# A change to a kernel

A Trainium2 kernel in Tile for eight cores. Each change is traced through the code before it is run; then its result is given, and at the end why.

## The inputs

From the reference program:

~~~python
kernel_name = 'mk_early_fusion_d1_tok_img768_r4_f15a4a'
~~~

The reference program's inputs, by name, type and shape, before any split over the cores:

~~~text
x: bfloat16 [64, 3, 224, 224]
txt: bfloat16 [64, 128, 192]
L0_tok_ln_gamma: bfloat16 [3840]
L0_tok_ln_beta: bfloat16 [3840]
L0_tok_W: bfloat16 [3840, 192]
L0_tok_b: bfloat16 [192]
L0_attn_norm_scale: bfloat16 [192]
L0_attn_norm_bias: bfloat16 [192]
L0_attn_W_attn: bfloat16 [192, 576]
L0_attn_b_attn: bfloat16 [576]
L0_attn_W_proj: bfloat16 [192, 192]
L0_attn_b_proj: bfloat16 [192]
L0_attn_sinks: bfloat16 [12]
L0_attn_rezero: bfloat16 [1]
L0_ffn_slots: bfloat16 [64, 192]
L0_ffn_scale: bfloat16 [64]
L0_ffn_fc1_weight: bfloat16 [64, 192, 768]
L0_ffn_fc1_bias: bfloat16 [64, 768]
L0_ffn_fc2_weight: bfloat16 [64, 768, 192]
L0_ffn_fc2_bias: bfloat16 [64, 192]
L0_ffn_norm_weight: bfloat16 [192]
~~~

## The kernel

This version passes the check below.

~~~python
import numpy as np
import ml_dtypes
import concourse.bass as bass
import concourse.tile as tile
from concourse import mybir
from concourse.libnrt import PhysicalAddress, get_dma_mask_from_physical, logical_to_physical_core_id
F32 = mybir.dt.float32
BF = mybir.dt.bfloat16
AF = mybir.ActivationFunctionType
OP = mybir.AluOpType
AX = mybir.AxisListType
GROUPS = [list(range(8))]
ALL = ("core_a", "core_b", "hbm")
T = 324
NB = 8
HB = 4
LMAX = 1e37
EPS = 1e-5
Q = 128
TP = 384
SHIFT = 112.0 * float(np.log(2.0))
def input_shard_spec():
    return {
        "x": (ALL, None, None, None),
        "txt": (ALL, None, None),
        "L0_ffn_fc1_weight": (ALL, None, None),
        "L0_ffn_fc1_bias": (ALL, None),
        "L0_ffn_fc2_weight": (ALL, None, None),
        "L0_ffn_fc2_bias": (ALL, None),
    }
def _consts():
    eye = np.eye(128, dtype=np.float32)
    s1 = np.zeros((128, 128), np.float32)
    s2 = s1.copy(); s3 = s1.copy(); s3x = s1.copy(); s4 = s1.copy(); s4x = s1.copy()
    zl = np.zeros((128, 184), np.float32); zr = zl.copy()
    zt = np.zeros((128, 176), np.float32); zb = zt.copy()
    for a in range(8):
        for w in range(16):
            p = a * 16 + w
            if w >= 1: s1[p, p - 1] = 1
            if w <= 14: s2[p, p + 1] = 1
            if a >= 1: s3[p, p - 16] = 1
            else: s3x[p, 7 * 16 + w] = 1
            if a <= 6: s4[p, p + 16] = 1
            else: s4x[p, w] = 1
        zl[a * 16, 88 + a] = 1
        zr[a * 16 + 15, 88 + a] = 1
    for w in range(16):
        zt[w, 80 + w] = 1
        zb[112 + w, 80 + w] = 1
    dup = np.zeros((128, 128), np.float32)
    for h in range(4):
        for i in range(16):
            for a in (0, 16):
                for c in (0, 16):
                    dup[h * 32 + a + i, h * 32 + c + i] = 1
    sel = np.zeros((128, 128), np.float32)
    for j in range(60):
        sel[j, 68 + j] = 1
    irow = np.zeros((128, 204), np.float32)
    irow[0, 16::17] = 2.0 ** -112
    cnt = np.zeros((128, 8), np.float32)
    for c in range(3):
        for f in range(2):
            cnt[:, c * 2 + f] = (eye + s1 + s2 + s3 + s4 + (s4x if f else s3x)).sum(0)
            o = c * 16 + f * 8
            cnt[:96, 6] += (zl[:, 88 - o:184 - o] + zr[:, 40 - o:136 - o]).sum(0)
        o = c * 16
        cnt[:96, 7] += (zt[:, 80 - o:176 - o] + zb[:, 32 - o:128 - o]).sum(0)
    cb = np.concatenate([eye, s1, s2, s3, s3x, s4, s4x, dup, zl, zr, zt, zb, sel, irow, np.zeros((128, 128), np.float32), cnt], 1).astype(ml_dtypes.bfloat16)
    fr = 1.0 / 10000.0 ** (np.arange(0, 16, 2, dtype=np.float32) / 16)
    ang = np.outer(fr, np.arange(T, dtype=np.float32))
    c, s = np.repeat(np.cos(ang), 2, 0), np.repeat(np.sin(ang), 2, 0)
    tab = np.tile(np.concatenate([c, s], 0), (4, 1)).astype(np.float32)
    hm = np.ones((128, 2), np.float32)
    for b in range(8):
        hm[b * 14, 0] = 0
        hm[b * 14 + 13, 1] = 0
    return cb, np.concatenate([tab, hm, cnt], 1)
def kernel(tc, ins, outs):
    nc = tc.nc
    out = outs[0]
    ins = {k: v[tuple(slice(None) for _ in v.shape)] for k, v in ins.items()}
    pe, ve, sc, gp, sy = nc.tensor, nc.vector, nc.scalar, nc.gpsimd, nc.sync
    cb_np, tab_np = _consts()
    cb_d = nc.inline_tensor(cb_np, name="cb")
    tab_d = nc.inline_tensor(tab_np, name="tab")
    pers = tc.sbuf_pool(name="pers", bufs=1)
    wk = tc.sbuf_pool(name="wk", bufs=2)
    ps = tc.psum_pool(name="ps", bufs=3)
    p0 = tc.sbuf_pool(name="p0", bufs=1)
    with pers as P1, wk as W:
        sc.preload_act_table_set("natural_log_exp_and_others")
        P0 = p0.__enter__()
        PS = ps.__enter__()
        def pm(shape, dt=F32, tag="m"):
            return PS.tile(shape, dt, name=tag, tag=tag)
        x = ins["x"]
        wr = P0.tile([128, 2, 15, 192], BF, name="wr")
        gam = P1.tile([128, 2, 15], BF, name="gam")
        bet = P1.tile([128, 2, 15], BF, name="bet")
        cb = P1.tile([128, cb_np.shape[1]], BF, name="cbt")
        xr = P0.tile([112, 3, 16, 224], BF, name="xr")
        tb = P0.tile([112, 2, 3, 224], BF, name="tb")
        gp.memset(tb[:], 0.0)
        sy.dma_start(out=gam[:], in_=ins["L0_tok_ln_gamma"].rearrange("(f p k) -> p f k", f=2, k=15))
        wrd = ins["L0_tok_W"].rearrange("(f p k) d -> p f k d", f=2, k=15)
        for f in range(2):
            (sy, sc)[f].dma_start(out=wr[:, f], in_=wrd[:, f])
        for b in range(NB):
            (sy, sc)[b % 2].dma_start(out=xr[b * 14:(b + 1) * 14].rearrange("p c r w -> p c (r w)"),
                                      in_=x[b].rearrange("c (h r) w -> h c (r w)", r=16))
        sy.dma_start(out=cb[:], in_=cb_d[:, :])
        sc.dma_start(out=tb[1:112, 0], in_=xr[0:111, :, 15, :])
        sc.dma_start(out=tb[0:111, 1], in_=xr[1:112, :, 0, :])
        eye = cb[:, 0:128]
        S1, S2, S3, S3X, S4, S4X, DUP = [cb[:, 128 * i:128 * (i + 1)] for i in range(1, 8)]
        ZL, ZR = cb[:, 1024:1208], cb[:, 1208:1392]
        ZT, ZB = cb[:, 1392:1568], cb[:, 1568:1744]
        SEL, IROW, ZERO, wcnt = cb[:, 1744:1872], cb[:, 1872:2076], cb[:, 2076:2204], cb[:, 2204:2212]
        tabh = P1.tile([128, T + 10], F32, name="tabt")
        sy.dma_start(out=tabh[:], in_=tab_d[:, :])
        tab = tabh[:, 0:T]
        sy.dma_start(out=bet[:], in_=ins["L0_tok_ln_beta"].rearrange("(f p k) -> p f k", f=2, k=15))
        tokb = P1.tile([1, 192], BF, name="tokb")
        sy.dma_start(out=tokb[:], in_=ins["L0_tok_b"].unsqueeze(0))
        txa = P1.tile([128, NB, 194], BF, name="txa")
        gp.memset(txa[:], 0.0)
        txb = P0.tile([68, NB, 192], BF, name="txb")
        sc.dma_start(out=txa[0:60, :, 0:192], in_=ins["txt"][:, 0:60, :].rearrange("b t d -> t b d"))
        sc.dma_start(out=txb[:], in_=ins["txt"][:, 60:128, :].rearrange("b t d -> t b d"))
        wa1 = P0.tile([128, 576], BF, name="wa1")
        wa2 = P0.tile([128, 576], BF, name="wa2")
        gp.memset(wa2[:], 0.0)
        sy.dma_start(out=wa1[:], in_=ins["L0_attn_W_attn"][0:128, :])
        sy.dma_start(out=wa2[64:128, :], in_=ins["L0_attn_W_attn"][128:192, :])
        sy.dma_start(out=wa2[0:1, :], in_=ins["L0_attn_b_attn"].unsqueeze(0))
        col = P1.tile([128, 4], BF, name="col")
        gp.memset(col[:], 0.0)
        gp.memset(col[0:1, 3:4], 1.0)
        for j, k in ((0, "L0_attn_norm_scale"), (2, "L0_attn_norm_bias")):
            v = ins[k].unsqueeze(1)
            sc.dma_start(out=col[:, j:j + 1], in_=v[0:128, :])
            sc.dma_start(out=col[64:128, j + 1:j + 2], in_=v[128:192, :])
        wp1r = P0.tile([128, 192], BF, name="wp1r")
        wp2r = P0.tile([128, 192], BF, name="wp2r")
        bpr = P0.tile([128, 192], BF, name="bpr")
        gp.memset(wp2r[0:64], 0.0)
        sy.dma_start(out=wp1r[:], in_=ins["L0_attn_W_proj"][0:128, :])
        sy.dma_start(out=wp2r[64:128, :], in_=ins["L0_attn_W_proj"][128:192, :])
        sy.dma_start(out=bpr[:], in_=ins["L0_attn_b_proj"].unsqueeze(0).broadcast_to((128, 192)))
        rz = P1.tile([128, 1], BF, name="rz")
        sc.dma_start(out=rz[:], in_=ins["L0_attn_rezero"].unsqueeze(0).broadcast_to((128, 1)))
        slr = P0.tile([64, 192], BF, name="slr")
        sc.dma_start(out=slr[:], in_=ins["L0_ffn_slots"][:, :])
        ssc = P1.tile([64, 1], BF, name="ssc")
        sc.dma_start(out=ssc[:], in_=ins["L0_ffn_scale"].unsqueeze(1))
        nwb = P1.tile([128, 192], BF, name="nwb")
        sy.dma_start(out=nwb[:], in_=ins["L0_ffn_norm_weight"].unsqueeze(0).broadcast_to((128, 192)))
        snk = P1.tile([128, 12], BF, name="snk")
        sy.dma_start(out=snk[:], in_=ins["L0_attn_sinks"].unsqueeze(0).broadcast_to((128, 12)))
        gw = P0.tile([128, 30, 192], BF, name="gw")
        ve.tensor_tensor(out=gw[:, :, 0:192], in0=wr[:].rearrange("p f k d -> p (f k) d"),
                         in1=gam[:].rearrange("p f k -> p (f k)").unsqueeze(2).broadcast_to((128, 30, 192)), op=OP.mult)
        ones = P1.tile([128, 128], BF, name="ones")
        gp.memset(ones[:], 1.0)
        onesf = P1.tile([1, 128], F32, name="onesf")
        gp.memset(onesf[:], 1.0)
        cm = pm([128, 192])
        for i in range(30):
            pe.matmul(cm[:], lhsT=ones[:], rhs=gw[:, i, :], start=(i == 0), stop=(i == 29))
        cmn = P1.tile([128, 192], F32, name="cmn")
        ve.tensor_scalar(out=cmn[:], in0=cm[:], scalar1=-1.0 / 3840, scalar2=None, op0=OP.mult)
        br = pm([1, 192])
        for i in range(30):
            pe.matmul(br[:], lhsT=bet[:].rearrange("p f k -> p (f k)")[:, i:i + 1],
                      rhs=wr[:].rearrange("p f k d -> p (f k) d")[:, i, :], start=(i == 0), stop=(i == 29))
        brs = P1.tile([1, 192], F32, name="brs")
        ve.tensor_tensor(out=brs[:], in0=br[:], in1=tokb[:], op=OP.add)
        gp.memset(onesf[:, 68:128], 0.0)
        brow = P1.tile([Q, 2, 192], F32, name="brow")
        for i in range(2):
            brb = pm([Q, 192])
            pe.matmul(brb[:], lhsT=(onesf[:, 0:1].broadcast_to((1, Q)) if i == 0 else onesf[:, 0:Q]), rhs=brs[:], start=True, stop=True)
            ve.tensor_copy(out=brow[:, i, :], in_=brb[:])
        weff = P1.tile([128, 8, 194], BF, name="weff")
        gp.memset(weff[:], 0.0)
        gp.tensor_copy(out=weff[:, :, 192], in_=wcnt)
        def g_(f, k):
            return gw[:, f * 15 + k, :]
        def fin_w(psw, g, n):
            ve.scalar_tensor_tensor(out=weff[:n, g, 0:192], in0=cmn[:n, 0:192], scalar=tabh[:n, T + 2 + g:T + 3 + g],
                                    in1=psw[:n, 0:192], op0=OP.mult, op1=OP.add)
        for f in range(2):
            for c in range(3):
                psw = pm([128, 192])
                mats = [(eye, f, c), (S1, f, 3 + c), (S2, f, 6 + c), (S3, f, 9 + c), (S4, f, 12 + c)]
                mats.append((S3X, 1, 9 + c) if f == 0 else (S4X, 0, 12 + c))
                for i, (m, ff, k) in enumerate(mats):
                    pe.matmul(psw[:], lhsT=m, rhs=g_(ff, k), start=(i == 0), stop=(i == 5))
                fin_w(psw, c * 2 + f, 128)
        for g in (6, 7):
            psw = pm([128, 192])
            if g == 6:
                mats = [(ZL[:, 88 - o:184 - o], f, 3 + c) for c in range(3) for f in range(2) for o in (c * 16 + f * 8,)]
                mats += [(ZR[:, 88 - o:184 - o], f, 6 + c) for c in range(3) for f in range(2) for o in (48 + c * 16 + f * 8,)]
            else:
                mats = [(ZT[:, 80 - o:176 - o], 0, 9 + c) for c in range(3) for o in (c * 16,)]
                mats += [(ZB[:, 80 - o:176 - o], 1, 12 + c) for c in range(3) for o in (48 + c * 16,)]
            for i, (m, f, k) in enumerate(mats):
                pe.matmul(psw[:96, :], lhsT=m, rhs=g_(f, k), start=(i == 0), stop=(i == len(mats) - 1))
            fin_w(psw, g, 96)
        XT = P1.tile([128, 8, NB, 196], BF, name="XT")
        psq = PS.tile([128, 16], F32, name="y", tag="y", bufs=1)
        rows = xr[:].rearrange("p c r w -> p (c r) w")
        for g in range(8):
            n = 128 if g < 6 else 96
            xg = P0.tile([112, 14, 128], BF, name="xg", bufs=3)
            if g < 6:
                c, f = g // 2, g % 2
                (ve, gp)[f].tensor_copy(out=xg[:].rearrange("p w (r q) -> p w r q", q=16),
                                        in_=xr[:, c, f * 8:f * 8 + 8, :].rearrange("p r (w q) -> p w r q", q=16))
            elif g == 6:
                gp.memset(xg[:, 0, 0:48], 0.0)
                gp.memset(xg[:, 13, 48:96], 0.0)
                ve.tensor_copy(out=xg[:, 1:14, 0:48], in_=rows[:, :, 15:208:16].rearrange("p r w -> p w r"))
                ve.tensor_copy(out=xg[:, 0:13, 48:96], in_=rows[:, :, 16:224:16].rearrange("p r w -> p w r"))
            else:
                for r in range(2):
                    (ve, gp)[r].tensor_scalar(out=xg[:, :, 48 * r:48 + 48 * r].rearrange("p w (c q) -> p w c q", q=16),
                                              in0=tb[:, r].rearrange("p c (w q) -> p w c q", q=16),
                                              scalar1=tabh[:112, T + r:T + r + 1], scalar2=None, op0=OP.mult)
            tp = [PS.tile([128, 1024], BF, name="s", tag="s", bufs=4) for j in range(2)]
            for w in range(14):
                pe.transpose(tp[w // 7][:n, (w % 7) * 112:(w % 7) * 112 + 112], xg[:, w, 0:n], eye[:112, :112])
            xq = P0.tile([128, NB, 196], BF, name="xq", bufs=2)
            for j in range(2):
                srcp = tp[j][:n, 0:784].rearrange("p (w b h) -> p b h w", w=7, b=8)
                (ve.tensor_copy, sc.copy)[j](out=XT[:n, g].rearrange("p b (h w) -> p b h w", w=14)[:, :, :, j * 7:j * 7 + 7], in_=srcp)
                sc.activation(out=xq[:n].rearrange("p b (h w) -> p b h w", w=14)[:, :, :, j * 7:j * 7 + 7], in_=srcp, func=AF.Square)
            for b in range(NB):
                for i in range(2):
                    t0, tn = ((0, 128), (128, 68))[i]
                    pe.matmul(psq[:tn, b * 2 + i:b * 2 + i + 1], lhsT=xq[:n, b, t0:t0 + tn], rhs=wcnt[:n, g:g + 1],
                              start=(g == 0 and b == 0 and i == 0), stop=(g == 7 and b == 7 and i == 1), skip_group_check=True)
        ssq = P1.tile([128, 16], F32, name="ssq")
        ve.memset(ssq[:], 1.0 - EPS)
        ve.tensor_scalar(out=ssq[:, 0:16:2], in0=psq[:, 0:16:2], scalar1=1.0 / 3840, scalar2=None, op0=OP.mult)
        ve.tensor_scalar(out=ssq[:68, 1:16:2], in0=psq[:68, 1:16:2], scalar1=1.0 / 3840, scalar2=None, op0=OP.mult)
        nscol = P1.tile([128, 2], F32, name="nscol")
        ve.tensor_copy(out=nscol[:], in_=col[:, 0:2])
        wsc = []
        wraw = []
        for ci, (wa, kn, kr) in enumerate(((wa1, 128, 128), (wa2, 128, 128))):
            raw = P0.tile([kr, 24, 32], BF, name="raw%d" % ci)
            qk = wa[:, 0:384].rearrange("p (h i) -> p h i", i=16)
            ve.tensor_copy(out=raw[:, :, 0:16], in_=qk)
            ve.tensor_scalar(out=raw[:, :, 16:32:2], in0=qk[:, :, 1:16:2], scalar1=-1.0, scalar2=None, op0=OP.mult)
            ve.tensor_copy(out=raw[:, :, 17:32:2], in_=qk[:, :, 0:16:2])
            s = P1.tile([128, 24 * 32], BF, name="ws%d" % ci)
            rf = raw[:].rearrange("p h i -> p (h i)")
            gp.tensor_scalar(out=s[:kn, 0:384], in0=rf[:kn, 0:384], scalar1=nscol[:kn, ci:ci + 1], scalar2=0.25, op0=OP.mult, op1=OP.mult)
            gp.tensor_scalar(out=s[:kn, 384:768], in0=rf[:kn, 384:768], scalar1=nscol[:kn, ci:ci + 1], scalar2=None, op0=OP.mult)
            wsc.append(s)
            wraw.append(rf)
        qkb = P1.tile([128, 6], F32, name="qkb")
        pb = pm([128, 6])
        for i in range(6):
            pe.matmul(pb[:, i:i + 1], lhsT=wraw[0][:, i * 128:(i + 1) * 128], rhs=col[:, 2:3], start=True, stop=False)
            pe.matmul(pb[:, i:i + 1], lhsT=wraw[1][:, i * 128:(i + 1) * 128], rhs=col[:, 3:4], start=False, stop=True)
        ve.tensor_scalar(out=qkb[:, 0:3], in0=pb[:, 0:3], scalar1=0.25, scalar2=None, op0=OP.mult)
        ve.tensor_copy(out=qkb[:, 3:6], in_=pb[:, 3:6])
        wv1 = P1.tile([128, 192], BF, name="wv1")
        wv2 = P1.tile([128, 192], BF, name="wv2")
        gp.tensor_scalar(out=wv1[:], in0=wa1[:, 384:576], scalar1=nscol[:, 0:1], scalar2=None, op0=OP.mult)
        gp.tensor_scalar(out=wv2[:], in0=wa2[:, 384:576], scalar1=nscol[:, 1:2], scalar2=None, op0=OP.mult)
        pv = pm([128, 192])
        pe.matmul(pv[:], lhsT=col[:, 2:3].broadcast_to((128, 128)), rhs=wa1[:, 384:576], start=True, stop=False)
        pe.matmul(pv[:], lhsT=col[:, 3:4].broadcast_to((128, 128)), rhs=wa2[:, 384:576], start=False, stop=True)
        bv = P1.tile([128, 192], F32, name="bv")
        ve.tensor_copy(out=bv[:], in_=pv[:])
        rzf = P1.tile([128, 1], F32, name="rzf")
        ve.tensor_copy(out=rzf[:], in_=rz[:])
        wp1 = P1.tile([128, 192], BF, name="wp1")
        wp2 = P1.tile([128, 192], BF, name="wp2")
        bpb = P1.tile([128, 192], F32, name="bpb")
        gp.tensor_scalar(out=bpb[:], in0=bpr[:], scalar1=rzf[:, 0:1], scalar2=None, op0=OP.mult)
        gp.tensor_scalar(out=wp1[:], in0=wp1r[:], scalar1=rzf[:, 0:1], scalar2=None, op0=OP.mult)
        gp.tensor_scalar(out=wp2[:], in0=wp2r[:], scalar1=rzf[:, 0:1], scalar2=None, op0=OP.mult)
        ngc = P1.tile([128, 12], F32, name="ngc")
        ve.tensor_scalar(out=ngc[:], in0=snk[:], scalar1=-1.0, scalar2=-SHIFT, op0=OP.mult, op1=OP.add)
        sst = P1.tile([64, 4], F32, name="sst")
        sq = P0.tile([64, 192], F32, name="sqs")
        sc.activation(out=sq[:], in_=slr[:], func=AF.Square, accum_out=sst[:, 0:1])
        ve.tensor_scalar(out=sst[:, 1:2], in0=sst[:, 0:1], scalar1=1e-10, scalar2=None, op0=OP.max)
        sc.activation(out=sst[:, 2:3], in_=sst[:, 1:2], func=AF.Ln)
        sc.activation(out=sst[:, 3:4], in_=sst[:, 2:3], func=AF.Exp, scale=-0.5)
        ve.tensor_tensor(out=sst[:, 0:1], in0=sst[:, 3:4], in1=ssc[:], op=OP.mult)
        sln = P0.tile([64, 192], BF, name="sln")
        ve.tensor_scalar(out=sln[:], in0=slr[:], scalar1=sst[:, 0:1], scalar2=None, op0=OP.mult)
        slp = pm([128, 128], BF)
        pe.transpose(slp[:, 0:64], sln[:, 0:128], eye[:64, :64])
        pe.transpose(slp[:, 64:128], sln[:, 64:192], eye[:64, :64])
        slT = P1.tile([128, 2, 128], BF, name="slT")
        gp.memset(slT[:], 0.0)
        ve.tensor_copy(out=slT[:, 0, 0:64], in_=slp[:, 0:64])
        ve.tensor_copy(out=slT[64:128, 1, 0:64], in_=slp[64:128, 64:128])
        h2 = P1.tile([Q, NB, 3, 192], F32, name="h2")
        gp.memset(h2[:, :, 2, :], 0.0)
        gp.tensor_copy(out=h2[0:68, :, 2, :], in_=txb[:])
        p0.__exit__(None, None, None)
        p2 = tc.sbuf_pool(name="p2", bufs=1)
        P2 = p2.__enter__()
        f1a = P2.tile([128, 8, 768], BF, name="f1a")
        f1b = P2.tile([65, 8, 768], BF, name="f1b")
        f2 = P2.tile([128, 8, 6, 192], BF, name="f2")
        b2 = P2.tile([32, 8, 192], BF, name="b2")
        sy.dma_start(out=f1a[:], in_=ins["L0_ffn_fc1_weight"][:, 0:128, :].rearrange("s i o -> i s o"))
        sy.dma_start(out=f1b[0:64], in_=ins["L0_ffn_fc1_weight"][:, 128:192, :].rearrange("s i o -> i s o"))
        sy.dma_start(out=f1b[64:65], in_=ins["L0_ffn_fc1_bias"].unsqueeze(0))
        sy.dma_start(out=f2[:], in_=ins["L0_ffn_fc2_weight"].rearrange("s (p k) d -> p s k d", p=128))
        sy.dma_start(out=b2[:], in_=ins["L0_ffn_fc2_bias"].unsqueeze(0).broadcast_to((32, 8, 192)))
        NZ = 2
        Vt = [P1.tile([Q, 3, 12, 17], BF, name="Vt%d" % i) for i in range(NZ)]
        KRt = [[P1.tile([Q, TP], BF, name="KR%d_%d" % (i, g)) for g in range(3)] for i in range(NZ)]
        PAt = [P1.tile([Q, 4, TP], BF, name="PA%d" % i) for i in range(2)]
        PBt = [P1.tile([Q, 4, T], BF, name="PB%d" % i) for i in range(2)]
        Edt = [P1.tile([Q, TP], BF, name="Ed%d" % i) for i in range(2)]
        for i in range(NZ):
            gp.memset(Vt[i][:, :, :, 16:17], 1.0)
            for g in range(3):
                gp.memset(KRt[i][g][:, T:TP], 0.0)
        for i in range(2):
            gp.memset(PAt[i][:, :, T:TP], 0.0)
            gp.memset(PBt[i][:, :, 264:T], 0.0)
            gp.memset(Edt[i][:, T:TP], 0.0)
        yin = [P1.tile([64, HB, 192], BF, name="yin%d" % i) for i in range(2)]
        EcT = P1.tile([64, NB, TP], BF, name="EcT")
        rcs = P1.tile([Q, NB, 3], F32, name="rcs")
        Lall = P1.tile([Q, NB, 3, 12], F32, name="Lall")
        live = {}
        def rsqrt_ln(dst, src, tmp):
            sc.activation(out=tmp, in_=src, func=AF.Ln)
            sc.activation(out=dst, in_=tmp, func=AF.Exp, scale=-0.5)
        def tpose(tp, src, c):
            for i in range(3):
                pe.transpose(tp[:, c * TP + i * Q:c * TP + (i + 1) * Q], src[:, i, c * 64:c * 64 + 128], eye)
        def tevac(eng, tp, c, nm):
            d = W.tile([128, TP], BF, name=nm, bufs=2)
            (sc.copy if eng is sc else eng.tensor_copy)(out=d[:], in_=tp[:, c * TP:(c + 1) * TP])
            return d
        def embed(b, qt="qa", qn=6):
            pt = pm([Q, 2, 256])
            st = W.tile([Q, 2, 8], F32, name="st")
            mv = W.tile([Q, 3, 8], F32, name="mv")
            bs = W.tile([Q, 3, 6], F32, name="bs")
            for i in range(2):
                t0, tn = i * Q, (Q, 68)[i]
                if i == 1:
                    pe.matmul(pt[:, 1, 0:193], lhsT=SEL, rhs=txa[:, b, 0:193], start=True, stop=False, skip_group_check=True)
                for g in range(8):
                    n = 128 if g < 6 else 96
                    pe.matmul(pt[:tn, i, 0:193], lhsT=XT[:n, g, b, t0:t0 + tn], rhs=weff[:n, g, 0:193],
                              start=(g == 0 and i == 0), stop=(g == 7 and i == 0), skip_group_check=True)
                    if g == 3:
                        yield
                if i == 1:
                    pe.matmul(pt[:, 1, 0:193], lhsT=ZERO, rhs=cb[:, 0:193], start=False, stop=True, skip_group_check=True)
                yield
            ve.bn_stats(out=bs[:, 2, :], in_=h2[:, b, 2, :])
            ve.bn_aggr(out=mv[:, 2, 0:2], in_=bs[:, 2, :])
            ve.tensor_scalar(out=st[:, :, 0], in0=pt[:, :, 192], scalar1=1.0 / 3840, scalar2=None, op0=OP.mult)
            ve.tensor_tensor(out=st[:, :, 2], in0=st[:, :, 0], in1=st[:, :, 0], op=OP.mult)
            ve.scalar_tensor_tensor(out=st[:, :, 3], in0=ssq[:Q, 2 * b:2 * b + 2], scalar=EPS, in1=st[:, :, 2], op0=OP.add, op1=OP.subtract)
            yield
            sc.activation(out=st[:, :, 4], in_=st[:, :, 3], func=AF.Ln)
            sc.activation(out=st[:, :, 5], in_=st[:, :, 4], func=AF.Exp, scale=-0.5)
            yield
            for i in range(2):
                ve.scalar_tensor_tensor(out=h2[:, b, i, :], in0=pt[:, i, 0:192], scalar=st[:, i, 5:6],
                                        in1=brow[:, i, :], op0=OP.mult, op1=OP.add)
            yield
            for i in range(2):
                ve.bn_stats(out=bs[:, i, :], in_=h2[:, b, i, :])
            for i in range(2):
                ve.bn_aggr(out=mv[:, i, 0:2], in_=bs[:, i, :])
            ve.tensor_scalar(out=mv[:, :, 2], in0=mv[:, :, 1], scalar1=EPS, scalar2=None, op0=OP.add)
            yield
            sc.activation(out=mv[:, :, 3], in_=mv[:, :, 2], func=AF.Ln)
            sc.activation(out=mv[:, :, 4], in_=mv[:, :, 3], func=AF.Exp, scale=-0.5)
            yield
            z = W.tile([Q, 3, 192], BF, name="z")
            for i in range(3):
                ve.tensor_scalar(out=z[:, i, :], in0=h2[:, b, i, :], scalar1=mv[:, i, 0:1], scalar2=mv[:, i, 4:5],
                                                     op0=OP.subtract, op1=OP.mult)
            yield
            tp = pm([128, 1024], BF)
            tpose(tp, z, 0)
            yield
            tpose(tp, z, 1)
            z1 = tevac(sc, tp, 0, "zT1")
            yield
            z2 = tevac(ve, tp, 1, "zT2")
            yield
            QA, KR, V = [], KRt[b % NZ], Vt[b % NZ]
            live[b] = (QA, KR, V)
            ps_ = {}
            def hb(i):
                gp.tensor_tensor(out=h2[:, b, i], in0=h2[:, b, i], in1=bpb[:], op=OP.add)
            def qk(n):
                p = pm([128, T])
                o = n[0] * 384 + n[1] * 128
                pe.matmul(p[:], lhsT=wsc[0][:, o:o + 128], rhs=z1[:, 0:T], start=True, stop=False)
                pe.matmul(p[:], lhsT=wsc[1][:, o:o + 128], rhs=z2[:, 0:T], start=False, stop=True)
                ps_[n] = p
            def rope(n):
                t = W.tile([128, T], BF, name=qt if n[0] == 0 else "ka", bufs=qn if n[0] == 0 else 3)
                ve.scalar_tensor_tensor(out=t[:], in0=ps_.pop(n)[:], scalar=qkb[:, n[0] * 3 + n[1]:n[0] * 3 + n[1] + 1], in1=tab, op0=OP.add, op1=OP.mult)
                if n[0] == 0:
                    QA.append(t)
                else:
                    ps_["ka", n[1]] = t
            def dup(g):
                p = pm([128, T])
                pe.matmul(p[:], lhsT=DUP, rhs=ps_.pop(("ka", g))[:], start=True, stop=True)
                ps_["pd"] = p
            def kr(g):
                sc.copy(out=KR[g][:, 0:T], in_=ps_.pop("pd")[:])
            def vm(i):
                p = pm([Q, 192])
                pe.matmul(p[:], lhsT=z1[:, i * Q:(i + 1) * Q], rhs=wv1[:], start=True, stop=False)
                pe.matmul(p[:], lhsT=z2[:, i * Q:(i + 1) * Q], rhs=wv2[:], start=False, stop=True)
                ps_["v"] = p
            def vev(i):
                ve.tensor_tensor(out=V[:, i, :, 0:16], in0=ps_.pop("v")[:].rearrange("p (h i) -> p h i", i=16),
                                 in1=bv[:].rearrange("p (h i) -> p h i", i=16), op=OP.add)
            qk((0, 0))
            yield
            rope((0, 0))
            qk((1, 0))
            yield
            for g in range(3):
                rope((1, g))
                if g < 2:
                    qk((0, g + 1))
                else:
                    vm(0)
                yield
                if g < 2:
                    rope((0, g + 1))
                else:
                    vev(0)
                dup(g)
                yield
                kr(g)
                hb(g)
                if g < 2:
                    qk((1, g + 1))
                else:
                    vm(1)
                yield
            vev(1)
            vm(2)
            yield
            vev(2)
            yield
        def post(b):
            y = yy[b]
            tp = pm([128, 1024], BF)
            tpose(tp, y, 0)
            yield
            tpose(tp, y, 1)
            y1_ = tevac(ve, tp, 0, "yT1")
            yield
            y2_ = tevac(sc, tp, 1, "yT2")
            yield
            bs2 = W.tile([Q, 3, 6], F32, name="bs2")
            ms = W.tile([Q, 8, 3], F32, name="ms")
            pp = None
            for i in range(4):
                if i:
                    ve.tensor_tensor(out=h2[:, b, i - 1, :], in0=pp[:], in1=h2[:, b, i - 1, :], op=OP.add)
                if i < 3:
                    pp = pm([Q, 192])
                    pe.matmul(pp[:], lhsT=y1_[:, i * Q:(i + 1) * Q], rhs=wp1[:], start=True, stop=False)
                    pe.matmul(pp[:], lhsT=y2_[:, i * Q:(i + 1) * Q], rhs=wp2[:], start=False, stop=True)
                if i:
                    ve.bn_stats(out=bs2[:, i - 1, :], in_=h2[:, b, i - 1, :])
                yield
            for i in range(3):
                ve.bn_aggr(out=ms[:, 0:2, i], in_=bs2[:, i, :])
            u = W.tile([Q, 3, 192], F32, name="u")
            uq = W.tile([Q, 192], BF, name="uq")
            yield
            for i in range(3):
                ve.scalar_tensor_tensor(out=u[:, i, :], in0=h2[:, b, i, :], scalar=ms[:, 0, i:i + 1], in1=nwb[:Q], op0=OP.subtract, op1=OP.mult)
            ve.tensor_scalar(out=ms[:, 2, :], in0=ms[:, 1, :], scalar1=1.0 + EPS, scalar2=EPS * EPS, op0=OP.mult, op1=OP.add)
            yield
            for i in range(3):
                sc.activation(out=uq[:], in_=u[:, i, :], func=AF.Square, accum_out=ms[:, 3, i:i + 1])
            yield
            ve.tensor_scalar(out=ms[:, 3, :], in0=ms[:, 3, :], scalar1=1e-30, scalar2=None, op0=OP.max)
            sc.activation(out=ms[:, 4:6, :], in_=ms[:, 2:4, :], func=AF.Ln)
            yield
            ve.tensor_tensor(out=ms[:, 6, :], in0=ms[:, 5, :], in1=ms[:, 4, :], op=OP.subtract)
            ve.tensor_scalar(out=ms[:, 6, :], in0=ms[:, 6, :], scalar1=float(np.log(1e-10)), scalar2=None, op0=OP.max)
            ve.tensor_tensor(out=ms[:, 7, :], in0=ms[:, 6, :], in1=ms[:, 4, :], op=OP.add)
            sc.activation(out=ms[:, 4, :], in_=ms[:, 7, :], func=AF.Exp, scale=-0.5)
            sc.activation(out=ms[:, 5, :], in_=ms[:, 6, :], func=AF.Exp, scale=0.5)
            yield
            tk = W.tile([Q, 3, 192], BF, name="tk")
            for i in range(3):
                ve.tensor_scalar(out=tk[:, i, :], in0=u[:, i, :], scalar1=ms[:, 4, i:i + 1], scalar2=None, op0=OP.mult)
            yield
            tp = pm([128, 1024], BF)
            tpose(tp, tk, 0)
            yield
            tpose(tp, tk, 1)
            tT1 = tevac(sc, tp, 0, "tT1")
            yield
            tT2 = tevac(ve, tp, 1, "tT2")
            yield
            ld = pm([Q, T])
            pe.matmul(ld[:], lhsT=slT[:, 0, :], rhs=tT1[:, 0:T], start=True, stop=False)
            pe.matmul(ld[:], lhsT=slT[:, 1, :], rhs=tT2[:, 0:T], start=False, stop=True)
            yield
            dm = W.tile([Q, 4], F32, name="dm")
            ve.tensor_reduce(out=dm[:, 0:1], in_=ld[:], axis=AX.X, op=OP.max, negate=True)
            yield
            Ed = Edt[b % 2]
            sc.activation(out=Ed[:, 0:T], in_=ld[:], func=AF.Exp, bias=dm[:, 0:1], accum_out=dm[:, 1:2])
            lc = pm([Q, 3, 64])
            for i in range(3):
                pe.matmul(lc[:, i, :], lhsT=tT1[:, i * Q:(i + 1) * Q], rhs=slT[:, 0, 0:64], start=True, stop=False)
                pe.matmul(lc[:, i, :], lhsT=tT2[:, i * Q:(i + 1) * Q], rhs=slT[:, 1, 0:64], start=False, stop=True)
            yield
            cmx = W.tile([Q, 3], F32, name="cmx")
            Ec = W.tile([Q, 3, 64], BF, name="Ec")
            ve.tensor_reduce(out=cmx[:], in_=lc[:], axis=AX.X, op=OP.max, negate=True)
            ve.reciprocal(out=dm[:, 2:3], in_=dm[:, 1:2])
            yield
            for i in range(3):
                sc.activation(out=Ec[:, i, :], in_=lc[:, i, :], func=AF.Exp, bias=cmx[:, i:i + 1], accum_out=rcs[:, b, i:i + 1])
            tpd = pm([128, 1024], BF)
            for i in range(3):
                pe.transpose(tpd[:, i * Q:(i + 1) * Q], Ed[:, i * Q:(i + 1) * Q], eye)
            yield
            DT = W.tile([Q, 3, 64], BF, name="DT")
            ve.tensor_tensor(out=DT[:], in0=tpd[:, 0:TP].rearrange("p (i s) -> p i s", i=3)[:, :, 0:64],
                             in1=ms[:, 5, :].unsqueeze(2).broadcast_to((Q, 3, 64)), op=OP.mult)
            for i in range(3):
                pe.transpose(tpd[:64, TP + i * Q:TP + (i + 1) * Q], Ec[:, i, :], eye)
            yield
            sc.copy(out=EcT[:, b, :], in_=tpd[:64, TP:2 * TP])
            py2 = pm([64, 192])
            for i in range(3):
                pe.matmul(py2[:], lhsT=DT[:, i, :], rhs=tk[:, i, :], start=(i == 0), stop=(i == 2))
            yield
            ve.tensor_scalar(out=yin[b // HB][:, b % HB, :], in0=py2[:], scalar1=dm[:64, 2:3], scalar2=None, op0=OP.mult)
            yield
        y1 = P2.tile([128, 8, 32], BF, name="y1")
        y2 = P2.tile([65, 8, 32], BF, name="y2")
        gp.memset(y2[64:65], 1.0)
        yall = [P2.tile([32, 8, 192], BF, name="yall%d" % i) for i in range(2)]
        yout = [P2.tile([32, 8, 192], BF, name="yout%d" % i) for i in range(2)]
        yret = [P2.tile([64, HB, 192], BF, name="yret%d" % i) for i in range(2)]
        OT = [[P2.tile([(Q, Q, 68)[i], HB, 192], BF, name="OT%d_%d" % (hf, i)) for i in range(3)] for hf in range(2)]
        every = [nc.dram_tensor("every%d" % hf, (8, HB, T, 192), BF)[:, :, :, :] for hf in range(2)]
        hpre = P2.tile([128, 8, 6, 32], F32, name="hpre")
        hT = P2.tile([128, 8, 6, 32], BF, name="hT")
        def a2a(dst, src, pat):
            with tc.collective(replica_groups=GROUPS, shared_outs=[dst[:]], sems=1) as cc:
                cc.remote_dma_broadcast_einops(dst[:], src[:], remote_sem=cc.sems[0], rearrange=pat)
                cc.wait_inc(cc.sems[0], 16, acquire=[dst[:]])
        def experts(hf):
            a2a(yall[hf], yin[hf], "R (S s) b d -> S (R b) s d")
            yield
            tp = pm([128, 2, 8, 32], BF)
            for s in range(8):
                pe.transpose(tp[:, 0, s, :], yall[hf][:, s, 0:128], eye[:32, :32])
            for s in range(8):
                pe.transpose(tp[:64, 1, s, :], yall[hf][:, s, 128:192], eye[:32, :32])
            yield
            ve.tensor_copy(out=y1[:], in_=tp[:, 0])
            ve.tensor_copy(out=y2[0:64], in_=tp[:64, 1])
            yield
            ph = None
            for s in range(0, 10, 2):
                if s:
                    ve.tensor_copy(out=hpre[:, s - 2:s], in_=ph[:])
                if s < 8:
                    ph = pm([128, 2, 6, 32])
                    for j in range(2):
                        for k in range(6):
                            pe.matmul(ph[:, j, k, :], lhsT=f1a[:, s + j, k:768:6], rhs=y1[:, s + j, :], start=True, stop=False)
                            pe.matmul(ph[:, j, k, :], lhsT=f1b[:, s + j, k:768:6], rhs=y2[:, s + j, :], start=False, stop=True)
                        yield
            sc.activation(out=hT[:].rearrange("p s k t -> p (s k t)"), in_=hpre[:].rearrange("p s k t -> p (s k t)"), func=AF.Gelu)
            sc.preload_act_table_set("natural_log_exp_and_others")
            yield
            yield
            po = None
            for s in range(0, 10, 2):
                if s:
                    ve.tensor_tensor(out=yout[hf][:, s - 2:s, :], in0=po[:], in1=b2[:, s - 2:s, :], op=OP.add)
                if s < 8:
                    po = pm([32, 2, 192])
                    for j in range(2):
                        for k in range(6):
                            pe.matmul(po[:, j, :], lhsT=hT[:, s + j, k, :], rhs=f2[:, s + j, k, :], start=(k == 0), stop=(k == 5))
                        yield
            yield
            ve.reciprocal(out=rcs[:, hf * HB:hf * HB + HB], in_=rcs[:, hf * HB:hf * HB + HB])
            a2a(yret[hf], yout[hf], "R (S b) s d -> S (R s) b d")
            yield
            yield
            pc = None
            prev = None
            for i in range(3):
                tn = (Q, Q, 68)[i]
                for c in range(HB):
                    b = hf * HB + c
                    if prev:
                        prev()
                    pc = pm([Q, 192])
                    pe.matmul(pc[:], lhsT=EcT[:, b, i * Q:(i + 1) * Q], rhs=yret[hf][:, c, :], start=True, stop=True)
                    def prev(pc=pc, b=b, i=i, c=c, tn=tn):
                        ve.scalar_tensor_tensor(out=OT[hf][i][:, c, :], in0=pc[:tn], scalar=rcs[:tn, b, i:i + 1],
                                                in1=h2[:tn, b, i, :], op0=OP.mult, op1=OP.add)
                    yield
            prev()
            yield
        def parts(d, hf):
            return [(d[:, i * Q:min(T, i * Q + Q), :].rearrange("b p d -> p b d"), OT[hf][i]) for i in range(3)]
        def emit(hf):
            ev = every[hf]
            with tc.collective(replica_groups=GROUPS, shared_outs=[ev[:]], sems=1, stream="o%d" % hf) as cc:
                for arm in tc.SwitchCoreId([mybir.EngineType.Pool]):
                    me = arm.logical % 8
                    root = logical_to_physical_core_id(arm.logical - me, arm.node_id_4, trn_type="TRN2")
                    pa = PhysicalAddress.from_phys(root, node_id=arm.node_id_4)
                    if me:
                        for d, o in parts(ev[me], hf):
                            cc.remote_dma(d, o[:], remote_sem=cc.sems[0],
                                          pid=pa.pnc, routing_id=pa.rid, dma_engine_mask=get_dma_mask_from_physical(arm.pa.phys, root))
                    else:
                        for d, o in parts(out[hf * HB:hf * HB + HB], hf):
                            gp.dma_start(out=d, in_=o[:])
                        cc.wait_entry_barrier(synchronizes=[ev[:]])
                        n = 3 * sum(bin(get_dma_mask_from_physical(
                            logical_to_physical_core_id(arm.logical + k, arm.node_id_4, trn_type="TRN2"), root)).count("1") for k in range(1, 8))
                        cc.wait_inc(cc.sems[0], n, acquire=[ev[:]])
                        gp.dma_start(out=out[:].rearrange("(r h b) t d -> r h (b t d)", h=2, b=HB)[1:8, hf].rearrange("r (p f) -> r p f", p=128),
                                     in_=ev[1:8].rearrange("r b t d -> r (b t d)").rearrange("r (p f) -> r p f", p=128))
        def exact(b):
            QA, KR, V = live.pop(b)
            y = W.tile([Q, 3, 192], BF, name="yx", bufs=1)
            gp.memset(y[:, 2, :], 0.0)
            for i in range(3):
                qn, kw = (Q, Q, 68)[i], min(T, (i + 1) * Q)
                for h in range(12):
                    g, q = h // 4, slice((h % 4) * 32, (h % 4) * 32 + 32)
                    S = PS.tile([Q, 512], F32, name="s", tag="s", bufs=4)
                    pe.matmul(S[:qn, 0:kw], lhsT=QA[g][q, i * Q:i * Q + qn], rhs=KR[g][q, 0:kw], start=True, stop=True)
                    SS = W.tile([Q, 3, 192], F32, name="u")[:].rearrange("p a d -> p (a d)")
                    sc.copy(out=SS[:qn, 0:kw], in_=S[:qn, 0:kw])
                    gp.affine_select(out=SS[:qn, i * Q:kw], in_=SS[:qn, i * Q:kw], pattern=[[-1, kw - i * Q]],
                                     compare_op=OP.is_ge, fill=-1e30, base=0, channel_multiplier=1)
                    m = W.tile([Q, 8], F32, name="mx")
                    ve.tensor_reduce(out=m[:qn, 0:1], in_=SS[:qn, 0:kw], axis=AX.X, op=OP.max)
                    ve.tensor_tensor(out=m[:qn, 1:2], in0=m[:qn, 0:1], in1=snk[:qn, h:h + 1], op=OP.max)
                    ve.tensor_scalar(out=m[:qn, 2:3], in0=m[:qn, 1:2], scalar1=-1.0, scalar2=None, op0=OP.mult)
                    Pn = W.tile([128, TP], BF, name="tT1", bufs=2)
                    sc.activation(out=Pn[:qn, 0:kw], in_=SS[:qn, 0:kw], func=AF.Exp, bias=m[:qn, 2:3], accum_out=m[:qn, 3:4])
                    sc.activation(out=m[:qn, 4:5], in_=snk[:qn, h:h + 1], func=AF.Exp, bias=m[:qn, 2:3])
                    ve.tensor_tensor(out=m[:qn, 5:6], in0=m[:qn, 3:4], in1=m[:qn, 4:5], op=OP.add)
                    ve.reciprocal(out=m[:qn, 6:7], in_=m[:qn, 5:6])
                    PT = W.tile([128, TP], BF, name="tT2", bufs=2)
                    for k in range(i + 1):
                        kn = min(Q, kw - k * Q)
                        tp = pm([128, 1024], BF)
                        pe.transpose(tp[:kn, 0:qn], Pn[:qn, k * Q:k * Q + kn], eye[:qn, :qn])
                        ve.tensor_copy(out=PT[:kn, k * Q:k * Q + qn], in_=tp[:kn, 0:qn])
                    yo = pm([Q, 16])
                    for k in range(i + 1):
                        kn = min(Q, kw - k * Q)
                        pe.matmul(yo[:qn, :], lhsT=PT[:kn, k * Q:k * Q + qn], rhs=V[:kn, k, h, 0:16], start=(k == 0), stop=(k == i))
                    ve.tensor_scalar(out=y[:qn, i, h * 16:h * 16 + 16], in0=yo[:qn, :], scalar1=m[:qn, 6:7], scalar2=None, op0=OP.mult)
            yy[b] = y
        def guard(hf):
            ok = W.tile([Q, 3, 192], F32, name="u")[:].rearrange("p a d -> p (a d)")[:, 0:HB * 36]
            okr = W.tile([Q, 1], BF, name="okr", bufs=1)
            oki = W.tile([1, 1], mybir.dt.int32, name="oki", bufs=1)
            ve.tensor_scalar(out=ok, in0=Lall[:, hf * HB:hf * HB + HB].rearrange("p b i h -> p (b i h)"),
                             scalar1=LMAX, scalar2=None, op0=OP.is_le)
            ve.tensor_reduce(out=okr[:], in_=ok, axis=AX.X, op=OP.min)
            p = pm([1, 1])
            pe.matmul(p[:], lhsT=okr[:], rhs=ones[:, 0:1], start=True, stop=True)
            ve.tensor_copy(out=oki[:], in_=p[:])
            n_ok = nc.values_load(oki[0:1, 0:1], min_val=0, max_val=128, skip_runtime_bounds_check_because="a count of 128 partitions")
            with tc.If(n_ok < 128):
                for b in range(hf * HB, hf * HB + HB):
                    xt = W.tile([68, 192], BF, name="xt", bufs=1)
                    gp.dma_start(out=xt[:], in_=ins["txt"][b, 60:128, :])
                    gp.memset(h2[:, b, 2, :], 0.0)
                    gp.tensor_copy(out=h2[0:68, b, 2, :], in_=xt[:])
                    for _ in embed(b, "qx", 3):
                        pass
                    exact(b)
                    for _ in post(b):
                        pass
        NE, NP, NX, SL = 26, 24, 37, 30
        yy = {}
        work = []
        def fill(n):
            for w in work:
                lo, hi, tot = w[1]
                want = 0 if n < lo else min(tot, -(-(n - lo + 1) * tot // (hi - lo)))
                while w[2] < want:
                    next(w[0])
                    w[2] += 1
        def drain():
            for w in work:
                while w[2] < w[1][2]:
                    next(w[0])
                    w[2] += 1
            work.clear()
        pend = []
        def scores(b, g, hf):
            QA, KR, V = live[b]
            Ss = [PS.tile([Q, 512], F32, name="s", tag="s", bufs=4) for r in range(4)]
            for lo, k in (((0, 0),) if hf == 0 else ((0, 1), (196, 2))):
                for r in range(4):
                    q = slice(r * 32, r * 32 + 32)
                    pe.matmul(Ss[r][:, lo:lo + T - k * Q], lhsT=KR[g][q, k * Q:(k + 1) * Q], rhs=QA[g][q, k * Q:T], start=True, stop=True)
            return Ss
        def pvs(p, r):
            b, g, hf, PT = p
            V = Vt[b % NZ]
            if hf == 0 and r == 0:
                py = PS.tile([Q, 204], F32, name="y", tag="y", bufs=1)
                pe.matmul(py[:], lhsT=ones[:], rhs=IROW, start=True, stop=False, skip_group_check=True)
                yy["py"] = py[:].rearrange("p (i h e) -> p i h e", i=3, e=17)
            pyv = yy["py"]
            for k in ((0,) if hf == 0 else (1, 2)):
                for i in range(k, 3):
                    lh = (PT[:, r, i * Q:(i + 1) * Q] if k == 0 else
                          PT[:, r, (i - 1) * Q:i * Q] if k == 1 else PT[:, r, 196:T])
                    pe.matmul(pyv[:, i, r, :], lhsT=lh, rhs=V[:, k, g * 4 + r, :], start=False, stop=(k == i), skip_group_check=True)
            if hf == 1 and r == 3:
                if g == 0:
                    yy[b] = W.tile([Q, 3, 192], BF, name="yy")
                y = yy[b]
                ve.tensor_copy(out=Lall[:, b, :, g * 4:g * 4 + 4], in_=pyv[:, :, :, 16])
                rl = W.tile([Q, 3, 4], F32, name="rl")
                ve.reciprocal(out=rl[:], in_=Lall[:, b, :, g * 4:g * 4 + 4])
                ve.tensor_tensor(out=y[:, :, g * 64:(g + 1) * 64].rearrange("p i (h e) -> p i h e", e=16), in0=pyv[:, :, :, 0:16],
                                 in1=rl[:].unsqueeze(3).broadcast_to((Q, 3, 4, 16)), op=OP.mult)
        ET = mybir.EngineType
        with tc.manual_schedule(engines={ET.PE, ET.Activation, ET.DVE, ET.Pool}):
            e0 = embed(0)
            for _ in range(18):
                next(e0)
            for b in range(NB):
                if b == 0:
                    work.append([e0, (0, 4, NE - 18), 0])
                if b + 1 < NB:
                    work.append([embed(b + 1), (0 if b else 5, SL - 2, NE), 0])
                if b:
                    work.append([post(b - 1), (6, SL, NP), 0])
                if b == HB + 1:
                    prev = pend.pop()
                    for r in range(4):
                        pvs(prev, r)
                    guard(0)
                    xs = experts(0)
                    work.append([xs, (0, SL, 20), 0])
                if b == HB + 2:
                    work.append([xs, (0, SL, NX - 20), 0])
                sl = 0
                for g in range(3):
                    for hf in range(2):
                        Ss = scores(b, g, hf)
                        fill(sl)
                        sl += 1
                        PT = (PAt, PBt)[hf][(b * 3 + g) % 2]
                        n = T if hf == 0 else 264
                        prev = pend.pop() if pend else None
                        for r in range(4):
                            sc.activation(out=PT[:, r, 0:n], in_=Ss[r][:, 0:n], func=AF.Exp, bias=ngc[:, g * 4 + r:g * 4 + r + 1])
                            if r % 2:
                                for o, w in (((0, Q),) if hf == 0 else ((0, Q), (196, 68))):
                                    gp.affine_select(out=PT[:, r - 1:r + 1, o:o + w], in_=PT[:, r - 1:r + 1, o:o + w], pattern=[[0, 2], [1, w]],
                                                     compare_op=OP.is_ge, fill=0.0, base=0, channel_multiplier=-1)
                            if prev:
                                pvs(prev, r)
                            fill(sl)
                            sl += 1
                        pend.append((b, g, hf, PT))
                assert sl == SL
                drain()
            prev = pend.pop()
            for r in range(4):
                pvs(prev, r)
            emit(0)
            for _ in post(NB - 1):
                pass
            guard(1)
            n = sum(1 for _ in experts(1))
            assert n == NX, n
            emit(1)
        p2.__exit__(None, None, None)
        ps.__exit__(None, None, None)
~~~

## The check

Each version is built for the chip and then run in the instruction-level simulator with its race detector on. The run must end, and the outputs must be finite and agree with the reference within bounds. A version can fail by a data race, a semaphore race, a deadlock, NaN or inf, wrong values, a read of memory that it has not written, or a refusal by the build. The simulator fills memory that was never written with NaN and refuses most reads of bytes that still belong to an earlier tile. Tile gives a tile its slot at its first write; tiles of one tag take their slots in the order in which the code first writes them, while other ready work may be reordered; a deadlock over slots is found when the kernel is built.

## Change 1, to the kernel above

~~~diff
--- before.py
+++ after.py
@@ -711,6 +711,7 @@
                         pass
         NE, NP, NX, SL = 26, 24, 37, 30
         yy = {}
+        SQ = []
         work = []
         def fill(n):
             for w in work:
@@ -726,12 +727,12 @@
                     w[2] += 1
             work.clear()
         pend = []
-        def scores(b, g, hf):
+        def scores(b, g, hf, h):
             QA, KR, V = live[b]
-            Ss = [PS.tile([Q, 512], F32, name="s", tag="s", bufs=4) for r in range(4)]
+            Ss = [PS.tile([Q, 512], F32, name="s", tag="s", bufs=4) for r in range(2)]
             for lo, k in (((0, 0),) if hf == 0 else ((0, 1), (196, 2))):
-                for r in range(4):
-                    q = slice(r * 32, r * 32 + 32)
+                for r in range(2):
+                    q = slice((2 * h + r) * 32, (2 * h + r) * 32 + 32)
                     pe.matmul(Ss[r][:, lo:lo + T - k * Q], lhsT=KR[g][q, k * Q:(k + 1) * Q], rhs=QA[g][q, k * Q:T], start=True, stop=True)
             return Ss
         def pvs(p, r):
@@ -778,9 +779,13 @@
                 if b == HB + 2:
                     work.append([xs, (0, SL, NX - 20), 0])
                 sl = 0
+                if b == 0:
+                    SQ.append(scores(0, 0, 0, 0) + scores(0, 0, 0, 1))
                 for g in range(3):
                     for hf in range(2):
-                        Ss = scores(b, g, hf)
+                        Ss = SQ.pop()
+                        SQ.append([])
+                        nx = (b, g, 1) if hf == 0 else (b, g + 1, 0) if g < 2 else (b + 1, 0, 0)
                         fill(sl)
                         sl += 1
                         PT = (PAt, PBt)[hf][(b * 3 + g) % 2]
@@ -792,6 +797,8 @@
                                 for o, w in (((0, Q),) if hf == 0 else ((0, Q), (196, 68))):
                                     gp.affine_select(out=PT[:, r - 1:r + 1, o:o + w], in_=PT[:, r - 1:r + 1, o:o + w], pattern=[[0, 2], [1, w]],
                                                      compare_op=OP.is_ge, fill=0.0, base=0, channel_multiplier=-1)
+                            if r % 2 and nx[0] < NB:
+                                SQ[0] += scores(*nx, r // 2)
                             if prev:
                                 pvs(prev, r)
                             fill(sl)
~~~

### Trace

1. The diff, in order:
 - Hunk 1 adds the Python list `SQ = []`.
 - Hunk 2 gives `scores` an argument `h`. It allocates two tiles of tag "s" (`bufs=4`) per call and uses partitions `(2*h+r)*32` onward of KR and QA.
 - Hunk 3 adds, at b = 0 only, `SQ.append(scores(0,0,0,0) + scores(0,0,0,1))`. It replaces `Ss = scores(b, g, hf)` by `Ss = SQ.pop()`, pushes an empty list, and computes `nx`.
 - Hunk 4 adds `SQ[0] += scores(*nx, r // 2)` after the affine_select of each odd r, when `nx[0] < NB`.
 - No semaphore, pool or constant changes.

2. Hunk 2, shapes. With h=0 the quadrants are 0 and 32. With h=1, r=0,1 gives 64 and 96. Two calls concatenated give four tiles, so `Ss[r]` for r=0..3 still means head g*4+r. `Ss[r][:, lo:lo+T-k*Q]` is unchanged: 0..324 for hf=0, 0..196 and 196..264 for hf=1, within 512 fp32, which is one bank. KR and QA slices start at the same partition. The legality and head mapping hold.

3. PSUM banks. Tag "m" takes 3, "y" takes 1 and "s" takes 4, 8 in total. Each score tile has its own bank, so matmuls of different row tiles never share one.

4. Hunk 3, first trip. Is the data for `scores(0,0,0,·)` there? The segments of `embed` are: 4 for the matmuls, then stats 5, Ln/Exp 6, h2 7, bn 8, act 9, z 10, transposes 11 to 13, `qk((0,0))` 14, `rope((0,0))` 15, g=0 in 16, 17 and 18, with `kr(0)` in 18. `for _ in range(18): next(e0)` has run all of these, so QA[0], KR[0] and `live[0]` exist before the call. Closed by that loop.

5. First steps at b=0. Step (0,0): pop four tiles, nx=(0,0,1). At r=1 the exps of Ss[0] and Ss[1] have been issued, then two new "s" tiles are written. They take the slots of those two once the exps finish. At r=3 the same happens with the other two. So exactly four tiles are live after each step, and each new pair waits only on exps already earlier in the ACT order. No cycle there.

6. Step (0,1) has nx=(0,1,0), called after fill(6). It needs QA[1] and KR[1]. The e0 work is `(0, 4, NE - 18)`, complete at fill(3), so both are written. `SQ.pop()` always meets exactly one list, since one is pushed straight after.

7. Last step of an image, (g=2, hf=1), nx=(b+1,0,0). Slots are fill(25), fill(26) after r=0, then `scores(b+1,0,0,0)` before fill(27). Progress of embed(b+1) at n=26: for b=0, ceil(22*26/23)=25; for b≥1, ceil(27*26/28)=26. `live[b+1]` is set after segment 13, QA[0] in 15 and KR[0] in 18. The keys are in place. A KeyError or stale key is excluded.

8. Rotation of K, V and Q. embed(b+1) writes `KRt[(b+1)%2]`, last read by image b-1, whose scores have all been issued by then. "qa" has 6 slots, three per image. embed(b+2) reuses those of image b, whose final reading scores are (b,2,1), issued during b. The early call reads only the new image. These hold.

9. Last trip, b=7: nx=(8,0,0), `nx[0] < NB` is false, so nothing is allocated and SQ ends as [[]]. `guard(1)` then runs with no pending score tile: all four Ss of (7,2,1) have had their exps issued. That guard has free slots.

10. What else uses tag "s" inside the loop? At the top of b == HB+1 = 5, before the pop, come `prev = pend.pop()`, four `pvs`, `guard(0)` and `experts(0)`. Inside guard's `with tc.If(n_ok < 128):`, `exact(b)` does `S = PS.tile([Q, 512], F32, name="s", tag="s", bufs=4)` and writes it by `pe.matmul(S[:qn, 0:kw], ...)`. Which tiles hold the four slots at that point? Step (4,2,1) had nx=(5,0,0), with 5 < 8, so at r=1 and r=3 it wrote four tiles of scores (5,0,0) into `SQ[0]`.

11. Who reads those four? Only `sc.activation(out=PT[:, r, 0:n], in_=Ss[r][:, 0:n], ...)` in step (5,0,0), coded after `guard(0)`. Before the change, no score tile was open here: those of (4,2,1) had been read, and those of (5,0,0) were allocated after the guard.

12. Can the scheduler move these exps ahead of the guard? The loop stands in `tc.manual_schedule(engines={PE, Activation, DVE, Pool})`, so ACT keeps code order, and the If is scheduled as one unit that outside instructions cannot enter. The exps on ACT stand behind the If, which itself contains ACT work (`sc.copy(out=SS...)`). Thus S in `exact(0)` needs a slot at its first write, the slot needs the release of the (5,0,0) tile, that release needs the exp, and the exp comes after the If. A cycle.

13. Does an untaken branch avoid it? Slots are assigned when the kernel is built, for every traced instruction, whatever `n_ok` would be at run time. The cycle is therefore met regardless of data.

14. Remaining place: the guard's `embed(b, "qx", 3)` rewrites KRt and Vt for both parities before image 5 has finished using them. That matters only if the branch executes, and its slots are no obstacle to the build. It ranks below the cycle.

15. Weighing. The steady pipeline is sound in slots, quadrants and producers. The fault is certain: with all four "s" banks held across `guard(0)` at b=5, the first `S` of `exact(0)` can never get a bank. The forecast is a slot deadlock, found when the kernel is built.

Verdict before the run: it deadlocks (chance of passing: 4 in 100).

### Result

The version deadlocked.

~~~text
concourse.bass_interp.DeadlockException: Deadlock detected!
Tile s_2910 (needed by I-2796, BassTileConditionalBlock from kernel.py::701) is waiting for a slot of tag 's' (without tag= or offset=, a tile's tag is its name) of pool 'ps' (bufs=4); all of that tag's slots are held by s_2733, s_2734, s_2757, s_2758.
If the tiles on a line above must be live at the same time, raise bufs= for their tag or give some of them another tag.
Core 0, ins I-7529, InstMatmult from kernel.py::363 deadlocked waiting for instruction I-2796, BassTileConditionalBlock from kernel.py::701 to start in instruction I-7529
Core 0, ins I-7529, InstMatmult from kernel.py::363 deadlocked waiting for instruction I-7521, InstMatmult from kernel.py::557 to start in instruction I-7529
Core 0, ins I-7530, InstMatmult from kernel.py::363 deadlocked waiting for instruction I-7529, InstMatmult from kernel.py::363 to start in instruction I-7530
Core 0, ins I-7530, InstMatmult from kernel.py::363 deadlocked waiting for instruction I-7521, InstMatmult from kernel.py::557 to start in instruction I-7530
Core 0, ins I-7531, InstMatmult from kernel.py::363 deadlocked waiting for instruction I-7530, InstMatmult from kernel.py::363 to start in instruction I-7531
Core 0, ins I-7534, InstRemoteDMABroadcastHostgenTriggerAnt from kernel.py::572 deadlocked waiting for instruction I-2796, BassTileConditionalBlock from kernel.py::701 to start in instruction I-7534
Core 0, ins I-7535, InstRegisterAlu from kernel.py::572 deadlocked waiting
~~~

## Trying a fix

Step 12 names this cycle. The conditional block I-2796 needs s_2910, its first score tile, while s_2733, s_2734, s_2757 and s_2758, the prefetched (5, 0, 0) tiles, hold all four slots. That one prefetch must follow `guard(0)`. The message is cut.

~~~diff
--- before.py
+++ after.py
@@ -780,6 +780,6 @@
                     work.append([xs, (0, SL, NX - 20), 0])
                 sl = 0
-                if b == 0:
-                    SQ.append(scores(0, 0, 0, 0) + scores(0, 0, 0, 1))
+                if b in (0, HB + 1):
+                    SQ[:] = [scores(b, 0, 0, 0) + scores(b, 0, 0, 1)]
                 for g in range(3):
                     for hf in range(2):
@@ -798,5 +798,5 @@
                                     gp.affine_select(out=PT[:, r - 1:r + 1, o:o + w], in_=PT[:, r - 1:r + 1, o:o + w], pattern=[[0, 2], [1, w]],
                                                      compare_op=OP.is_ge, fill=0.0, base=0, channel_multiplier=-1)
-                            if r % 2 and nx[0] < NB:
+                            if r % 2 and nx[0] < NB and nx != (HB + 1, 0, 0):
                                 SQ[0] += scores(*nx, r // 2)
                             if prev:
~~~

At b = 5 the four exps of (4, 2, 1) precede the guard, so its score tiles find free slots. The scores of (5, 0, 0) are then written after it, as in the passing kernel. The slice assignment replaces the empty list left by the skipped prefetch, so `SQ` keeps one entry of four tiles. The other prefetches are untouched, and `guard(1)` has no pending tiles. The remaining risk is a hidden slot or ordering fault after image 5, which looks small. Chance of passing: 92 in 100.

The patched version passed the check.

The run confirms that the build finds slots for every tile and that the outputs pass; it does not show the guard's branch being taken, and the patched version was not run on a chip. The patch cures the fault. It gives up one prefetch, across the boundary from image 4 to image 5; the other prefetches stay. Another place to mend is `S` in `exact`: `S = pm([Q, 512])` would take tag "m" and could keep that prefetch.

## Why change 1 failed

The deciding rule comes from the message and from Tile's scheduling of an `If` as a unit: the block needs its slots even if the branch is never taken. The kernel before the change had the same `S` line. It was protected because image 5's scores were allocated after the guard.

On a chip. The build stops while the instructions are being ordered, so no program exists and nothing reaches a chip.

The trace in hindsight. Steps 10 to 13 decided it, by the real cause. The result settles the question of step 13, whether an untaken branch escapes the cycle: it does not.

Step 14's second fault is real in the code when the branch is taken: `embed(3)` overwrites `KRt[1]` and `Vt[1]`, which hold image 5. The kernel before the change has it too, and so has the patched version, which writes the scores of (5, 0, 0) after the guard. No run shown here reports the branch as taken, so none is evidence about this path.

To carry over. When tiles are prefetched across a loop boundary in a manual schedule, list every block between their write and their last read, untaken `If` bodies included. Check that none of them needs more slots of a tag than the prefetch leaves free.
